# Tail of the attention phase: the last head pair of the last batch handled in two query halves, with its final softmax normalisation moved to VectorE

A Trainium2 kernel in raw Bass, reviewed for correctness before it was run.

## The reference

~~~python
import numpy as np
import jax
import jax.numpy as jnp
def _softmax(x, axis=-1):
    return jax.nn.softmax(x, axis=axis)
def _gelu(x):
    return jax.nn.gelu(x, approximate=True)
def _silu(x):
    return jax.nn.silu(x)
def _sigmoid(x):
    return jax.nn.sigmoid(x)
def _layernorm(x, axis=-1, eps=1e-05):
    m = jnp.mean(x, axis=axis, keepdims=True)
    v = jnp.var(x, axis=axis, keepdims=True)
    return (x - m) / jnp.sqrt(v + eps)
def _scatter_add(tgt, idx, src, axis=0):
    return tgt.at[idx].add(src)
def _segment_sum(src, seg, n):
    return jax.ops.segment_sum(src, seg, n)
kernel_name = 'mk_adaln_d1_jaxref_r8_597daf'
def setup_inputs(seed: int=0):
    np.random.seed(seed)
    _w = jnp.asarray
    def _L0_attn_setup():
        import jax, jax.numpy as jnp
        import numpy as np
        import math
        NUM_BUCKETS = 32
        MAX_DISTANCE = 128
        N_HEAD = 16
        HEAD_DIM = 64
        HIDDEN = 128
        def _rel_buckets(S):
            half = NUM_BUCKETS // 2
            max_exact = half // 2
            coeff = (half - max_exact) / math.log(MAX_DISTANCE / max_exact)
            pos = jnp.arange(S, dtype=jnp.int32)
            rel = pos[None, :] - pos[:, None]
            arel = jnp.abs(rel)
            base = jnp.where(rel > 0, half, 0)
            distant = max_exact + (jnp.log(jnp.maximum(arel, 1).astype(jnp.float32) / max_exact) * coeff).astype(jnp.int32)
            distant = jnp.minimum(distant, half - 1)
            return base + jnp.where(arel < max_exact, arel, distant)
        key = jax.random.key(seed)
        k1, k2, k3, k4 = jax.random.split(key, 4)
        B, S = (2, 256)
        std = 1.0 / math.sqrt(HIDDEN)
        x = jax.random.normal(k1, (B, S, HIDDEN), dtype=jnp.float32)
        emb_weight = jax.random.normal(k2, (NUM_BUCKETS, N_HEAD), dtype=jnp.float32) * 0.5
        qkv_w = jax.random.normal(k3, (3 * N_HEAD * HEAD_DIM, HIDDEN), dtype=jnp.float32) * std
        o_w = jax.random.normal(k4, (HIDDEN, N_HEAD * HEAD_DIM), dtype=jnp.float32) * std
        return {'x': x, 'emb_weight': emb_weight, 'qkv_w': qkv_w, 'o_w': o_w}
    _L0_attn_in = _L0_attn_setup()
    def _L0_ffn_setup():
        import jax, jax.numpy as jnp
        import numpy as np
        NUM_EXPERTS = 160
        TOP_K = 8
        ROUTED_SCALE = 2.5
        HIDDEN = 128
        INTER = 64
        key = jax.random.key(seed)
        ks = jax.random.split(key, 7)
        B, S = (1, 256)
        return {'hidden_states': jax.random.normal(ks[0], (B, S, HIDDEN), dtype=jnp.float32), 'router_w': jax.random.normal(ks[1], (NUM_EXPERTS, HIDDEN), dtype=jnp.float32) * 0.02, 'expert_bias': jnp.zeros((NUM_EXPERTS,), dtype=jnp.float32), 'w_gate': jax.random.normal(ks[2], (NUM_EXPERTS, INTER, HIDDEN), dtype=jnp.float32) * 0.02, 'w_down': jax.random.normal(ks[3], (NUM_EXPERTS, HIDDEN, INTER), dtype=jnp.float32) * 0.02, 'w_gate_shared': jax.random.normal(ks[4], (INTER, HIDDEN), dtype=jnp.float32) * 0.02, 'w_down_shared': jax.random.normal(ks[5], (HIDDEN, INTER), dtype=jnp.float32) * 0.02}
    _L0_ffn_in = _L0_ffn_setup()
    _L0_c = _w((lambda *s: np.random.randn(*s).astype(np.float32) * 0.05)(4, 128))
    _L0_wmod = _w((lambda *s: np.random.randn(*s).astype(np.float32) * 0.05)(128, 6 * 128) * 128 ** (-0.5))
    _d = {'L0_attn_x': _L0_attn_in['x'], 'L0_attn_emb_weight': _L0_attn_in['emb_weight'], 'L0_attn_qkv_w': _L0_attn_in['qkv_w'], 'L0_attn_o_w': _L0_attn_in['o_w'], 'L0_ffn_router_w': _L0_ffn_in['router_w'], 'L0_ffn_expert_bias': _L0_ffn_in['expert_bias'], 'L0_ffn_w_gate': _L0_ffn_in['w_gate'], 'L0_ffn_w_down': _L0_ffn_in['w_down'], 'L0_ffn_w_gate_shared': _L0_ffn_in['w_gate_shared'], 'L0_ffn_w_down_shared': _L0_ffn_in['w_down_shared'], 'L0_c': _L0_c, 'L0_wmod': _L0_wmod}
    _x0 = _d['L0_attn_x']
    _d['L0_attn_x'] = jax.random.normal(jax.random.fold_in(jax.random.key(seed), 1), (4, 512, 128), dtype=_x0.dtype)
    del _x0
    return _d
def reference(L0_attn_x, L0_attn_emb_weight, L0_attn_qkv_w, L0_attn_o_w, L0_ffn_router_w, L0_ffn_expert_bias, L0_ffn_w_gate, L0_ffn_w_down, L0_ffn_w_gate_shared, L0_ffn_w_down_shared, L0_c, L0_wmod):
    def _L0_attn_ref(x, emb_weight, qkv_w, o_w):
        import jax, jax.numpy as jnp
        import numpy as np
        import math
        NUM_BUCKETS = 32
        MAX_DISTANCE = 128
        N_HEAD = 16
        HEAD_DIM = 64
        HIDDEN = 128
        def _rel_buckets(S):
            half = NUM_BUCKETS // 2
            max_exact = half // 2
            coeff = (half - max_exact) / math.log(MAX_DISTANCE / max_exact)
            pos = jnp.arange(S, dtype=jnp.int32)
            rel = pos[None, :] - pos[:, None]
            arel = jnp.abs(rel)
            base = jnp.where(rel > 0, half, 0)
            distant = max_exact + (jnp.log(jnp.maximum(arel, 1).astype(jnp.float32) / max_exact) * coeff).astype(jnp.int32)
            distant = jnp.minimum(distant, half - 1)
            return base + jnp.where(arel < max_exact, arel, distant)
        B, S, D = x.shape
        qkv = x @ qkv_w.T
        qkv = qkv.reshape(B, S, 3, N_HEAD, HEAD_DIM)
        q = qkv[:, :, 0].transpose(0, 2, 1, 3)
        k = qkv[:, :, 1].transpose(0, 2, 1, 3)
        v = qkv[:, :, 2].transpose(0, 2, 1, 3)
        bias = emb_weight[_rel_buckets(S)]
        bias = bias.transpose(2, 0, 1)[None]
        scale = HEAD_DIM ** (-0.5)
        scores = jnp.einsum('bhqd,bhkd->bhqk', q, k) * scale + bias
        attn = jax.nn.softmax(scores, axis=-1)
        a = jnp.einsum('bhqk,bhkd->bhqd', attn, v)
        a = a.transpose(0, 2, 1, 3).reshape(B, S, N_HEAD * HEAD_DIM)
        return a @ o_w.T
    def _L0_ffn_ref(hidden_states, router_w, expert_bias, w_gate, w_down, w_gate_shared, w_down_shared):
        import jax, jax.numpy as jnp
        import numpy as np
        NUM_EXPERTS = 160
        TOP_K = 8
        ROUTED_SCALE = 2.5
        HIDDEN = 128
        INTER = 64
        B, S, H = hidden_states.shape
        x = hidden_states.reshape(-1, H)
        T = x.shape[0]
        logits = x @ router_w.T + expert_bias[None, :]
        probs = jax.nn.sigmoid(logits)
        top_w, top_idx = jax.lax.top_k(probs, TOP_K)
        top_w = top_w / (jnp.sum(top_w, axis=-1, keepdims=True) + 1e-09)
        top_w = top_w * ROUTED_SCALE
        combine = jnp.zeros((T, NUM_EXPERTS), dtype=x.dtype)
        combine = combine.at[jnp.arange(T)[:, None], top_idx].set(top_w)
        h1 = jax.nn.silu(jnp.einsum('th,eih->eti', x, w_gate))
        h1w = h1 * combine.T[:, :, None]
        routed = jnp.einsum('eti,ehi->th', h1w, w_down)
        shared = jax.nn.silu(x @ w_gate_shared.T) @ w_down_shared.T
        return (routed + shared).reshape(B, S, H)
    x = L0_attn_x
    mod = (_silu(L0_c) @ L0_wmod).reshape(L0_c.shape[0], 6, 1, -1)
    sa, ca, ga, sb, cb, gb = (mod[:, 0], mod[:, 1], mod[:, 2], mod[:, 3], mod[:, 4], mod[:, 5])
    ga = (2 * (ga >= 0) - 1) * jnp.maximum(jnp.abs(ga), 0.25)
    gb = (2 * (gb >= 0) - 1) * jnp.maximum(jnp.abs(gb), 0.25)
    h = _layernorm(x, axis=-1) * (1 + ca) + sa
    x = x + ga * _L0_attn_ref(h, L0_attn_emb_weight, L0_attn_qkv_w, L0_attn_o_w)
    h = _layernorm(x, axis=-1) * (1 + cb) + sb
    x = x + gb * _L0_ffn_ref(h, L0_ffn_router_w, L0_ffn_expert_bias, L0_ffn_w_gate, L0_ffn_w_down, L0_ffn_w_gate_shared, L0_ffn_w_down_shared)
    return x
_drawn_inputs = setup_inputs
def setup_inputs(seed=0):
    import zlib
    import numpy as np
    out = dict(_drawn_inputs(seed))
    spreads = {'L0_ffn_expert_bias': (0.0, 0.8)}
    factors = {'L0_attn_emb_weight': 2.717,
     'L0_ffn_router_w': 8.0,
     'L0_ffn_w_gate': 8.0,
     'L0_ffn_w_down': 8.0,
     'L0_ffn_w_gate_shared': 8.0,
     'L0_ffn_w_down_shared': 8.0}
    for name, (base, spread) in spreads.items():
        noise = np.random.default_rng([zlib.crc32(name.encode()), seed]).standard_normal(out[name].shape)
        drawn = base * np.exp(spread * noise) if base else spread * noise
        out[name] = jnp.asarray(drawn.astype(out[name].dtype))
    for name, factor in factors.items():
        out[name] = (out[name] * factor).astype(out[name].dtype)
    return out
~~~

## The kernel before

This version passed the check below.

Parts that the change does not touch are left out, as marked.

~~~python
import math
from contextlib import ExitStack
import numpy as np
import concourse.bass as bass
from concourse import mybir
from concourse.alu_op_type import AluOpType as ALU
F32 = mybir.dt.float32
F32R = mybir.dt.float32r
ACT = mybir.ActivationFunctionType
AX = mybir.AxisListType
P = 128
B, S, D = 4, 512, 128
H, HD = 16, 64
NBUCKET, MAXDIST = 32, 128
E, I, TOPK = 160, 64, 8
ROUTED = 2.5
LN_EPS, SUM_EPS = 1e-5, 1e-9
T = B * S
QT = S // P
NT = T // P
HPAIRS = H // 2
UNITS = 2 * QT
EPAIRS = E // 2
STRIP = 2 * S - P
QKV = 3 * H * HD
HIGH, LOW = 0, 1
PASSES = ((HIGH, HIGH), (HIGH, LOW), (LOW, HIGH))
BANK_PROJ, BANK_S, BANK_T, BANK_O, BANK_Y = 0, 2, 4, 6, 7
BANK_ACC, BANK_G = 0, 4
DEPTH = 4
HALF = T // 2
ROUND = 2 * DEPTH
LAG = 3
def adaln_block(nc, x, emb, qkv_t, o_t, router_t, expert_bias, gate_t_in, down_t, gate_shared_t,
                down_shared_t, c_t, wmod, bucket_onehot, identity, out):
    G = HPAIRS * UNITS
    PAIR_STACKED = 4 * 16
    STACKED = PAIR_STACKED * HPAIRS // 2
    bias_rows = nc.dram_tensor("bias_rows", [H, 2 * S], F32, kind="Internal").ap()
    comb_rows = nc.dram_tensor("comb_rows", [EPAIRS, 2, T], F32, kind="Internal").ap()
    ctx = ExitStack()
    with ctx:
        def sb(name, shape, dt=F32):
            return ctx.enter_context(nc.sbuf_tensor(name, shape, dt))
        def sem(name):
            return ctx.enter_context(nc.semaphore(name))
        ps = ctx.enter_context(nc.psum_tensor("ps", [P, 8, 512], F32))
# ... lines 48 to 54 left out
        PT = sb("PT", [P, 2, 2 * QT * S])
# ... lines 56 to 82 left out
        ebias = sb("ebias", [P, 2])
        values = v_sb[:, :, :, :].rearrange("p a t n -> p (a t n)")
        onehot = work[0:NBUCKET, 0:2 * S]
        row_sb = work[0:H, 2 * S:4 * S]
        xn = work[:, 2048:4096].rearrange("p (n d) -> p n d", d=D)
        qkv_in = work[:, 4096:4096 + QKV]
        h_full = (prob[:, 0, :], work[:, 4096 + QKV:4096 + QKV + S], work[:, 4096 + QKV + S:8192],
                  prob[:, UNITS - 1, :])
        wmod_sb = strips[:, 0:6 * D]
        emb_sb = strips[0:NBUCKET, 6 * D:6 * D + H]
# ... lines 93 to 96 left out
        comb = work[:, 4096:4096 + NT * E].rearrange("p (n e) -> p n e", e=E)
        probsT = prob[:, UNITS - B:UNITS, :]
        probsT2 = prob[0:E - P, 0:B, :]
        cb = strips[:, 0:DEPTH * T].rearrange("p (r t) -> p r t", r=DEPTH)
        combT = strips[:, 8192:8192 + T]
        combT2 = strips[0:E - P, 10240:10240 + T]
        w_in = strips[:, 12288:12288 + DEPTH * 2 * P].rearrange("p (r n) -> p r n", r=DEPTH)
        wT_flat = wT[:, :, :].rearrange("p a n -> p (a n)")
        w_parts = wT_flat[:, 0:DEPTH * 4 * P].rearrange("p (r m n) -> p r m n", r=DEPTH, m=2)
        silu = values.rearrange("p (a n) -> p a n", a=2)
        weighted = work[:, 0:4 * HALF].rearrange("p (a n) -> p a n", n=HALF)
        h_high = stack[:, :, :, :, :].rearrange("p a b c s -> p (a b c s)").rearrange("p (a n) -> p a n", n=HALF)
        h_low = wT_flat[:, 2 * HALF:6 * HALF].rearrange("p (a n) -> p a n", n=HALF)
        hw = prob[:, 0:B, :]
        shared_hidden = (oT[0:I, 0, :], oT[0:I, 1, :], strips[0:I, 13312:13312 + S], strips[0:I, 13312 + S:13312 + 2 * S])
        ld = {n: sem("ld_" + n) for n in ("ident", "c", "wmod", "emb", "onehot", "x0", "x", "qkv0", "qkv1", "ow",
                                          "small", "row", "hcur") + tuple(
            f"strips{n}" for n in range(HPAIRS))}
        sil_done, mod_mm = sem("sil_done"), sem("mod_mm")
        row_mm, row_out = sem("row_mm"), sem("row_out")
        grp_mm, grp_high, grp_used = sem("grp_mm"), sem("grp_high"), sem("grp_used")
        var_done, std_done, xn_done, full_done = sem("var_done"), sem("std_done"), sem("xn_done"), sem("full_done")
        dve_step, s_stats = sem("dve_step"), sem("new_stats")
        w_high, w_split = sem("w_high"), sem("w_split")
        s_qk, s_qkh, s_qkl = sem("qk_projected"), sem("qk_high"), sem("qk_low")
        s_stack = [[sem("stack_even0"), sem("stack_even1")], [sem("stack_odd0"), sem("stack_odd1")]]
        s_s, s_ttr, s_exp, s_t = sem("scores"), sem("biased"), sem("exped"), sem("transposed")
        s_ca, s_cd = sem("copied_by_act"), sem("copied_by_dve")
        s_v, s_vc, s_pv = sem("v_projected"), sem("v_copied"), sem("pv_done")
        s_rinv, s_prob, s_o = sem("sums_inverted"), sem("normalised"), sem("o_copied")
        s_ymm, s_yg, s_ytr, s_x2 = sem("y_added"), sem("y_gated"), sem("y_transposed"), sem("x_updated")
        s_comb_late = sem("combine_late")
        s_first_rows = [sem(f"first_rows_loaded{r}") for r in range(DEPTH)]
        s_aggr, s_var2, s_rstd2, s_half = sem("moments"), sem("variance_eps"), sem("rstd2"), sem("minus_half_set")
        s_back, s_kept = sem("probs_transposed"), sem("top_kept")
        s_lg, s_sig, s_comb, s_ctr, s_cev = (sem("logits"), sem("sigmoid"), sem("combine"),
                                                    sem("comb_transposed"), sem("comb_copied"))
        s_cst = [sem(f"comb_stored{b}") for b in range(B)]
        s_sg, s_ss = sem("shared_gate"), sem("shared_silu")
        s_wi = [sem(f"weights_loaded{r}") for r in range(DEPTH)]
        s_cb = [sem(f"rows_loaded{r}") for r in range(DEPTH)]
        s_wh, s_w = sem("weights_high"), sem("weights_split")
        s_g, s_silu, s_mul, s_d = sem("gated"), sem("silu_done"), sem("weighted"), sem("down_done")
        s_hh, s_hl = sem("weighted_high"), sem("weighted_low")
        s_z, s_ztr, s_fin, s_out = sem("z_done"), sem("z_transposed"), sem("final"), sem("stored")
        QKV_STEPS = (0, 2, 4, 1, 3, 5)
        FIRST_ORDER = (0, 3, 1, 2)
        FIRST_BANKS = (BANK_S, BANK_O, BANK_Y, BANK_T + 1)
        X2_AHEAD = 1
        def copied(b, g):
            return (s_ca if g % 2 == 0 else s_cd), b * (G // 2) + (g // 2 + 1)
        def copy_unit(copy, n, u):
            head, qt = divmod(u, QT)
            dst = PT[:, n % 2, head * QT * S:(head + 1) * QT * S].rearrange("p (k s) -> p k s", s=S)
            return copy(dst[:, :, qt * P:(qt + 1) * P],
                        ps[:, BANK_T + u % 2, :].rearrange("p (k s) -> p k s", s=P))
        NORMED = (BANK_PROJ, BANK_PROJ + 1, BANK_PROJ, BANK_PROJ + 1)
        LOGITS = BANK_S
        PROBS = (BANK_T, BANK_O, BANK_T, BANK_O)
        COMBS = BANK_PROJ
        SHARED_ORDER = (2, 3, 0, 1)
        SHARED = (BANK_G, BANK_G + 1, BANK_ACC + 2, BANK_ACC + 3)
        apart = sem("apart")
        block = ctx.enter_context(nc.Block())
        @block.sync
        def _(sp):
# ... lines 163 to 186 left out
            def stack_pair(b, n):
                par = n % 2
                if n >= 2:
                    sp.wait_ge(s_s, b * G + UNITS * (n - 1))
                    sp.sem_inc(apart, 1)
                projected = b * HPAIRS + (n + 1)
# ... lines 193 to 195 left out
                for head, own, _ in halves:
                    sp.dma_start(stack[own, par, head, :, :].bitcast(F32),
                                 qkH[own, :, :].bitcast(F32)).then_inc(s_stack[par][head], 16)
                sp.wait_ge(s_qkl, projected)
                sp.sem_inc(apart, 1)
                for head, own, other in halves:
                    sp.dma_start(stack[other, par, head, :, :].bitcast(F32),
                                 qk[own, 0:4:3, :].bitcast(F32)).then_inc(s_stack[par][head], 16)
                    sp.dma_start(kLow[par][own, head, :].bitcast(F32),
                                 qkL[own, 1, :].bitcast(F32)).then_inc(s_stack[par][head], 16)
                    sp.dma_start(kLow[par][other, head, :].bitcast(F32),
                                 qkL[own, 1, :].bitcast(F32)).then_inc(s_stack[par][head], 16)
            stack_pair(0, 0)
            load_strips(1)
            stack_pair(0, 1)
            load_strips(2)
            sp.dma_start(woT[:, :, :], o_t.rearrange("(n p) d -> p n d", p=P)).then_inc(ld["ow"], 16)
            stack_pair(0, 2)
            load_strips(3)
# ... lines 215 to 233 left out
            def load_weights(i, r):
                at = i * (DEPTH * P) + r * P
                sp.dma_start(w_in[:, r, 0:P], gate_t_in[:, bass.ds(at, P)]).then_inc(s_wi[r], 16)
                sp.dma_start(w_in[:, r, P:2 * P], down_t[bass.ds(at, P), :]).then_inc(s_wi[r], 16)
            def load_rows(i, r, tokens=slice(0, T), loaded=None):
                for half in range(2):
                    row = comb_rows[bass.ds(i * DEPTH + r, 1), half, tokens]
# ... lines 241 to 267 left out
        def _(pe):
            pe.wait_ge(ld["emb"], 16)
            pe.wait_ge(ld["onehot"], 16)
            for half in range(2):
                nc.tensor.matmul(ps[0:H, BANK_PROJ + half, :], emb_sb, onehot[:, half * 512:(half + 1) * 512],
                                 start=True, stop=True).then_inc(row_mm, 1)
            pe.wait_ge(sil_done, 1)
            pe.wait_ge(ld["wmod"], 16)
# ... lines 276 to 280 left out
            def transpose_first(b):
                pe.wait_ge(xn_done, b + 1)
                for t in range(QT):
                    last = nc.tensor.transpose(ps[:, FIRST_BANKS[b], t * P:(t + 1) * P], xn[:, QT * b + t, :],
                                               ident[:, :])
                last.then_inc(grp_mm, 1)
            def project_qk(b, n):
# ... lines 288 to 292 left out
                if n >= 2:
                    pe.wait_ge(s_vc, b * HPAIRS + n)
                for part in range(2):
                    for k, (a, m) in enumerate(PASSES):
                        last = nc.tensor.matmul(ps[:, BANK_PROJ + part, :],
                                                wT[:, a, part * H * HD + hp * P:part * H * HD + (hp + 1) * P],
                                                hcur[:, m, :], start=k == 0, stop=k == 2)
                last.then_inc(s_qk, 1)
            def project_v(b, i):
                half, hp = i % 2, 2 * (i // 2) % HPAIRS
                pe.wait_ge(s_qkl, b * HPAIRS + max(i + 1, 2))
                for t in (2 * half, 2 * half + 1):
                    for k, (a, m) in enumerate(PASSES):
                        last = nc.tensor.matmul(
                            ps[:, BANK_PROJ + half, (t % 2) * 256:(t % 2 + 1) * 256],
                            hcur[:, a, t * P:(t + 1) * P],
                            wT[:, m, 2 * H * HD + hp * P:2 * H * HD + (hp + 2) * P],
                            start=k == 0, stop=k == 2)
                last.then_inc(s_v, 1)
            def scores(b, n, u):
                head, qt = divmod(u, QT)
                par, g = n % 2, n * UNITS + u
                if qt == 0:
                    pe.wait_ge(s_stack[par][head], b * STACKED + PAIR_STACKED * (n // 2 + 1))
                if g >= 2:
                    pe.wait_ge(s_ttr, b * G + (g - 1))
                nc.tensor.matmul(ps[:, BANK_S + g % 2, :], stack[:, par, head, 0, qt * P:(qt + 1) * P],
                                 stack[:, par, head, 1, :], start=True, stop=False)
                nc.tensor.matmul(ps[:, BANK_S + g % 2, :], stack[:, par, head, 0, qt * P:(qt + 1) * P],
                                 kLow[par][:, head, :], start=False, stop=True).then_inc(s_s, 1)
            def transpose_probs(b, n, u):
                g = UNITS * n + u
                pe.wait_ge(s_prob, b * G + (g + 1))
                if g >= 2:
                    pe.wait_ge(*copied(b, g - 2))
                for kb in range(QT):
                    last = nc.tensor.transpose(ps[:, BANK_T + u % 2, kb * P:(kb + 1) * P],
                                               prob[:, u, kb * P:(kb + 1) * P], ident[:, :])
                last.then_inc(s_t, 1)
            def attend(b, n, kb):
                if kb == 0:
                    for unit in (UNITS - 2, UNITS - 1):
                        pe.wait_ge(*copied(b, UNITS * n + unit))
                    pe.wait_ge(s_vc, b * HPAIRS + (2 * (n // 2) + 2))
                    if n >= 1:
                        pe.wait_ge(s_o, b * HPAIRS + n)
                for head in range(2):
                    last = nc.tensor.matmul(
                        ps[head * HD:(head + 1) * HD, BANK_O, :],
                        v_sb[:, (n // 2) % 2, kb, (n % 2) * P + head * HD:(n % 2) * P + (head + 1) * HD],
                        PT[:, n % 2, (head * QT + kb) * S:(head * QT + kb + 1) * S],
                        start=kb == 0, stop=kb == QT - 1, skip_group_check=True)
                if kb == QT - 1:
                    last.then_inc(s_pv, 1)
            def project_out(b, n):
                hp = n % HPAIRS
                pe.wait_ge(s_o, b * HPAIRS + (n + 1))
                if hp == 0:
                    pe.wait_ge(s_x2, b + (n // HPAIRS + X2_AHEAD))
                nc.tensor.matmul(ps[:, BANK_Y, :], woT[:, hp, :], oT[:, n % 2, :], start=hp == 0,
                                 stop=hp == HPAIRS - 1, skip_group_check=True).then_inc(s_ymm, 1)
            def transpose_y(b):
                pe.wait_ge(s_yg, b + 1)
                for t in range(QT):
                    last = nc.tensor.transpose(ps[:, BANK_Y, t * P:(t + 1) * P], yT[:, t * P:(t + 1) * P], ident[:, :])
                last.then_inc(s_ytr, 1)
            def transpose_normed(b):
                pe.wait_ge(xn_done, B + b + 1)
                if b >= 2:
                    pe.wait_ge(full_done, B + b - 1)
                else:
                    pe.wait_ge(s_vc, B * HPAIRS)
                for t in range(QT):
                    last = nc.tensor.transpose(ps[:, NORMED[b], t * P:(t + 1) * P], xn2[:, QT * b + t, :], ident[:, :])
                last.then_inc(grp_mm, 1)
            def logits(b):
                pe.wait_ge(full_done, B + b + 1)
                pe.wait_ge(s_ttr, B * G)
                if b >= 1:
                    pe.wait_ge(s_sig, 2 * b)
                nc.tensor.matmul(ps[:, LOGITS, :], routerT[:, 0:P], h2[:, b, :], start=True,
                                 stop=True).then_inc(s_lg, 1)
                nc.tensor.matmul(ps[0:E - P, LOGITS + 1, :], routerT[:, P:E], h2[:, b, :], start=True,
                                 stop=True).then_inc(s_lg, 1)
            def pair(b, n, final=False):
                scores(b, n, 0)
                scores(b, n, 1)
                if n >= 2:
                    attend(b, n - 2, 2)
                    attend(b, n - 2, 3)
                if n == 0:
                    project_qk(b, 1)
# ... lines 385 to 401 left out
                if n >= 1:
                    attend(b, n - 1, 0)
                    attend(b, n - 1, 1)
                transpose_probs(b, n, 0)
                transpose_probs(b, n, 1)
                scores(b, n, 6)
                scores(b, n, 7)
                if n == HPAIRS + 1:
                    transpose_y(b)
                if not (final and n >= HPAIRS - 2):
                    project_qk(b, n + 2)
                if final and n == HPAIRS - 1:
                    transpose_normed(0)
                    transpose_normed(1)
                transpose_probs(b, n, 2)
                transpose_probs(b, n, 3)
            transpose_first(0)
            pe.wait_ge(row_out, 2)
            pe.wait_ge(w_split, 2)
            pe.wait_ge(grp_used, 1)
            project_qk(0, 0)
            for b in range(1, B):
                transpose_first(b)
            pair(0, 0)
            pair(0, 1)
            pe.wait_ge(w_split, 6)
            pe.wait_ge(ld["ow"], 16)
            for b in range(B - 1):
                for n in range(2, HPAIRS + 2):
                    pair(b, n)
            for n in range(2, HPAIRS):
                pair(B - 1, n, True)
            attend(B - 1, HPAIRS - 2, 2)
            attend(B - 1, HPAIRS - 2, 3)
            transpose_probs(B - 1, HPAIRS - 1, 4)
            transpose_probs(B - 1, HPAIRS - 1, 5)
            project_out(B - 1, HPAIRS - 2)
            pe.wait_ge(ld["small"], 80)
            logits(0)
            transpose_probs(B - 1, HPAIRS - 1, 6)
            transpose_probs(B - 1, HPAIRS - 1, 7)
            transpose_normed(2)
            for kb in range(QT):
                attend(B - 1, HPAIRS - 1, kb)
            logits(1)
            project_out(B - 1, HPAIRS - 1)
            def transpose_sigmoids(b):
                pe.wait_ge(s_sig, 2 * (b + 1))
                if b == 0:
                    for unit in (UNITS - 2, UNITS - 1):
                        pe.wait_ge(*copied(B - 1, G - UNITS + unit))
                elif b == 1:
                    pe.wait_ge(s_x2, B + X2_AHEAD)
                else:
                    pe.wait_ge(s_kept, b - 1)
                for t in range(QT):
                    at = ps[:, PROBS[b] + t // 2, (t % 2) * E:(t % 2 + 1) * E]
                    nc.tensor.transpose(at[:, 0:P], probsT[:, b, t * P:(t + 1) * P], ident[:, :])
                    last = nc.tensor.transpose(at[:, P:E], probsT2[:, b, t * P:(t + 1) * P], ident[0:E - P, 0:E - P])
                last.then_inc(s_back, 1)
            def transpose_comb(b):
                if b < B - 1:
                    pe.wait_ge(s_comb, b + 1)
                else:
                    pe.wait_ge(s_comb_late, 1)
                if b == 0:
                    pe.wait_ge(full_done, 2 * B)
                else:
                    pe.wait_ge(s_cev, 2 * b)
                bank = COMBS
                for t in range(QT):
                    nc.tensor.transpose(ps[:, bank, t * P:(t + 1) * P], comb[:, QT * b + t, 0:P], ident[:, :])
                for t in range(QT):
                    last = nc.tensor.transpose(ps[0:E - P, bank + 1, t * P:(t + 1) * P], comb[:, QT * b + t, P:E],
                                               ident[:, :])
                last.then_inc(s_ctr, 1)
            def shared_gate(n):
# ... lines 479 to 481 left out
                if n == 2:
                    pe.wait_ge(s_kept, 3)
                nc.tensor.matmul(ps[0:I, SHARED[b], :], wgsT[:, :], h2[:, b, :], start=True,
                                 stop=True).then_inc(s_sg, 1)
            def shared_down(n):
                b = SHARED_ORDER[n]
                pe.wait_ge(s_ss, n + 1)
                nc.tensor.matmul(ps[:, BANK_ACC + b, :], wdsT[:, :], shared_hidden[b], start=True, stop=False,
                                 skip_group_check=True)
            transpose_sigmoids(0)
# ... lines 492 to 523 left out
            def round_of(i, first):
                for k in range(ROUND):
# ... lines 526 to 540 left out
                    if not (first and k < LAG):
                        pe.wait_ge(s_hl, i * ROUND + (k + 1 - LAG))
                        down(k - LAG, False).then_inc(s_d, 1)
            rounds = EPAIRS // DEPTH
            round_of(0, True)
# ... lines 546 to 559 left out
        def _(act):
# ... lines 561 to 565 left out
            def qkv_high(part):
                act.wait_ge(ld[f"qkv{part}"], 16)
                for k in QKV_STEPS[3 * part:3 * part + 3]:
                    nc.scalar.mul(wT[:, HIGH, k * 512:(k + 1) * 512], qkv_in[:, k * 512:(k + 1) * 512],
                                  HD ** -0.5 if k < 2 else 1.0).then_inc(w_high, 1)
            def first_high(n):
                b = FIRST_ORDER[n]
                act.wait_ge(full_done, n + 1)
                nc.scalar.copy(hcur[:, HIGH, :] if b == 0 else hT[:, b, HIGH, :], h_full[b]).then_inc(grp_high, 1)
            deviation(slice(0, QT), 1)
            for half in range(2):
# ... lines 577 to 580 left out
            def qk_high(b, n):
                act.wait_ge(s_qk, b * HPAIRS + (n + 1))
                if n >= 1:
                    for head in range(2):
                        act.wait_ge(s_stack[(n - 1) % 2][head], b * STACKED + PAIR_STACKED * ((n - 1) // 2 + 1))
                nc.scalar.copy(qkH[:, :, :], ps[:, BANK_PROJ:BANK_PROJ + 2, :]).then_inc(s_qkh, 1)
            def exponential(b, n, u):
                act.wait_ge(s_ttr, b * G + (UNITS * n + u + 1))
                nc.scalar.activation(prob[:, u, :], prob[:, u, :], ACT.Exp, bias=nmax[:, u:u + 1],
                                     scale=-1.0, accum_out=rsum[:, u:u + 1]).then_inc(s_exp, 1)
            def copy_probs(b, n, u):
                act.wait_ge(s_t, b * G + (UNITS * n + u + 1))
                if u == 0 and n >= 2:
                    act.wait_ge(s_pv, b * HPAIRS + (n - 1))
                copy_unit(nc.scalar.copy, n, u).then_inc(s_ca, 1)
            def copy_v(b, i):
                act.wait_ge(s_v, b * HPAIRS + (i + 1))
                half = i % 2
                nc.scalar.copy(v_sb[:, (i // 2) % 2, 2 * half:2 * half + 2, :].rearrange("p t n -> p (t n)"),
                               ps[:, BANK_PROJ + half, :]).then_inc(s_vc, 1)
            def pair(b, n, final=False):
                exponential(b, n, 0)
                exponential(b, n, 1)
# ... lines 604 to 638 left out
            def modulate(b):
                act.wait_ge(grp_mm, B + b + 1)
                nc.scalar.activation(h2[:, b, :], ps[:, NORMED[b], :], ACT.Identity, bias=modT[:, 3, b:b + 1],
                                     scale=modT[:, 4, b:b + 1]).then_inc(full_done, 1)
            def sigmoids(b):
                act.wait_ge(s_t, B * G - B + b + 1)
# ... lines 645 to 692 left out
            def round_of(i, first, final):
                for k in range(ROUND):
# ... lines 695 to 700 left out
                    if first and k == 0:
                        copy_comb(3)
                        store_comb(3)
                    if not (first and k == 0):
                        product_high(i, k - 1)
                    if half == 1 and not (final and r >= DEPTH - 2):
                        weights_high(i + (r + 2) // DEPTH, (r + 2) % DEPTH)
            rounds = EPAIRS // DEPTH
# ... lines 709 to 711 left out
            shared_silu(3)
            round_of(0, True, False)
            with act.Fori(1, rounds - 1) as i:
                round_of(i, False, False)
            round_of(rounds - 1, False, True)
            product_high(rounds, -1)
            for b in range(B):
                act.wait_ge(s_d, rounds * ROUND - (b < 2))
                nc.scalar.activation(hw[:, b, :], ps[:, BANK_ACC + b, :], ACT.Copy,
                                     scale=modT[:, 5, b:b + 1]).then_inc(s_z, 1)
        @block.gpsimd
        def _(pool):
            def normalise(b, n, u):
                if u % 2 == 0:
                    pool.wait_ge(s_rinv, b * (G // 2) + (UNITS * n + u) // 2 + 1)
                nc.gpsimd.tensor_scalar(prob[:, u, :], prob[:, u, :], rinv[:, u:u + 1], None,
                                        ALU.mult).then_inc(s_prob, 1)
            def invert_deviation(b):
                tiles = slice(QT * b, QT * (b + 1))
                pool.wait_ge(s_var2, b + 1)
                nc.gpsimd.tensor_tensor(rstd[:, tiles], mv[:, tiles, 1], minus_half[:, :], ALU.pow).then_inc(s_rstd2, 1)
            def scale_comb(b):
                pool.wait_ge(s_kept, b + 1)
                for t in range(QT * b, QT * (b + 1)):
                    last = nc.gpsimd.tensor_scalar(comb[:, t, :], comb[:, t, :], tsum[:, 1, t:t + 1], None, ALU.mult)
                last.then_inc(s_comb, 1)
            nc.gpsimd.memset(minus_half[:, :], -0.5).then_inc(s_half, 1)
            pool.wait_ge(s_half, 1)
            for b in range(B):
                for n in range(HPAIRS):
                    for u in range(UNITS):
                        if b >= 1 and n == 4 and u == 0:
                            invert_deviation(b - 1)
                        normalise(b, n, u)
            invert_deviation(B - 1)
            for b in range(3):
                scale_comb(b)
        @block.vector
        def _(dve):
            steps = [0]
            def then(ins):
                steps[0] += 1
                ins.then_inc(dve_step, 1)
                dve.wait_ge(dve_step, steps[0])
            def statistics(b):
                for t in range(QT):
                    last = nc.vector.bn_stats(stats[:, QT * b + t, :], x_all[:, b, t * D:(t + 1) * D])
                then(last)
                for t in range(QT):
                    last = nc.vector.bn_aggr(mv[:, QT * b + t, :], stats[:, QT * b + t, :])
                return last
            def add_eps(tiles):
                nc.vector.tensor_scalar_add(mv[:, tiles, 1], mv[:, tiles, 1], LN_EPS).then_inc(var_done, 1)
            def invert_deviation(tiles, count):
                dve.wait_ge(std_done, count)
                then(nc.vector.reciprocal(rstd[:, tiles], std[:, tiles]))
            def norm(b, dst):
                for n in range(QT * b, QT * (b + 1)):
                    last = nc.vector.tensor_scalar(dst[:, n, :], x_all[:, b, (n % QT) * D:(n % QT + 1) * D],
                                                   mv[:, n, 0:1], rstd[:, n:n + 1], ALU.subtract, ALU.mult)
                last.then_inc(xn_done, 1)
            def qkv_low(n):
                k = QKV_STEPS[n]
                dve.wait_ge(w_high, n + 1)
                nc.vector.scalar_tensor_tensor(
                    out=wT[:, LOW, k * 512:(k + 1) * 512], in0=qkv_in[:, k * 512:(k + 1) * 512],
                    scalar=HD ** -0.5 if k < 2 else 1.0, in1=wT[:, HIGH, k * 512:(k + 1) * 512].bitcast(F32),
                    op0=ALU.mult, op1=ALU.subtract).then_inc(w_split, 1)
            def modulate(n):
                b = FIRST_ORDER[n]
                dve.wait_ge(grp_mm, b + 1)
                nc.vector.tensor_scalar(h_full[b], ps[:, FIRST_BANKS[b], :], modT[:, 1, b:b + 1], modT[:, 0, b:b + 1],
                                        ALU.mult, ALU.add).then_inc(full_done, 1)
            def modulated_low(n, dst, src):
                dve.wait_ge(grp_high, n + 1)
# ... lines 787 to 821 left out
            def add_bias(b, n, u):
# ... lines 823 to 827 left out
                if n >= 1:
                    dve.wait_ge(s_t, b * G + (g - UNITS + 1))
                dve.sem_inc(apart, 1)
                if u == 0 and b == 0 and n < HPAIRS:
# ... lines 832 to 838 left out
            def copy_probs(b, n, u):
                dve.wait_ge(s_t, b * G + (UNITS * n + u + 1))
                if u == 1 and n >= 2:
                    dve.wait_ge(s_pv, b * HPAIRS + (n - 1))
                copy_unit(nc.vector.tensor_copy, n, u).then_inc(s_cd, 1)
            def invert_sums(b, n, u):
                g = UNITS * n + u
                dve.wait_ge(s_exp, b * G + (g + 2))
                if n >= 1:
                    dve.wait_ge(s_prob, b * G + (g - UNITS + 2))
                nc.vector.reciprocal(rinv[:, u:u + 2], rsum[:, u:u + 2]).then_inc(s_rinv, 1)
            def copy_o(b, n):
                dve.wait_ge(s_pv, b * HPAIRS + (n + 1))
                if n >= 2:
                    dve.wait_ge(s_ymm, b * HPAIRS + (n - 1))
                nc.vector.tensor_copy(oT[:, n % 2, :], ps[:, BANK_O, :]).then_inc(s_o, 1)
            def gate_y(b):
                dve.wait_ge(s_ymm, b * HPAIRS + HPAIRS)
                nc.vector.tensor_scalar(yT[:, :], ps[:, BANK_Y, :], modT[:, 2, bass.ds(b, 1)], None,
                                        ALU.mult).then_inc(s_yg, 1)
            def new_statistics(b):
                dve.wait_ge(s_x2, b + (1 + X2_AHEAD))
# ... lines 861 to 865 left out
            def update_x(b):
                dve.wait_ge(s_ytr, b + 1)
                x_b = x_all[:, bass.ds(b, 1), :].rearrange("p o n -> p (o n)")
                nc.vector.tensor_tensor(x_b, x_b, ps[:, BANK_Y, :], ALU.add).then_inc(s_x2, 1)
            def moments(b):
                dve.wait_ge(s_stats, b + 1)
# ... lines 872 to 878 left out
            def norm2(b):
                dve.wait_ge(s_rstd2, b + 1)
                norm(b, xn2)
            def pair(b, n, final=False):
                add_bias(b, n, 0)
                add_bias(b, n, 1)
# ... lines 885 to 902 left out
                invert_sums(b, n, 2)
                if n == 3 and b >= 1:
                    moments(b - 1)
                add_bias(b, n, 4)
                add_bias(b, n, 5)
                if n == HPAIRS + 1:
                    gate_y(b)
                if n == 0:
                    qkv_low(3)
# ... lines 912 to 914 left out
                invert_sums(b, n, 4)
                if n == 3 and b >= 1:
                    variance_eps(b - 1)
                add_bias(b, n, 6)
                add_bias(b, n, 7)
                if n == 0:
                    first_low(2)
                    first_low(3)
                copy_probs(b, n, 3)
                invert_sums(b, n, 6)
                if not (final and n >= HPAIRS - 2):
                    qk_low(b, n + 2)
                elif n == HPAIRS - 2:
                    norm2(0)
                    norm2(1)
            qk_low(0, 0)
            then(statistics(3))
            add_eps(slice(QT, NT))
            invert_deviation(slice(QT, NT), 2)
            for b in range(1, B):
                norm(b, xn)
            modulate(1)
            pair(0, 0)
            pair(0, 1)
            sign_gates()
            for b in range(B - 1):
                for n in range(2, HPAIRS + 2):
                    pair(b, n)
            for n in range(2, HPAIRS):
                pair(B - 1, n, True)
            copy_o(B - 1, HPAIRS - 2)
            copy_probs(B - 1, HPAIRS - 1, 5)
            norm2(2)
            copy_probs(B - 1, HPAIRS - 1, 7)
            copy_o(B - 1, HPAIRS - 1)
            gate_y(B - 1)
            update_x(B - 1)
            new_statistics(B - 1)
            moments(B - 1)
            variance_eps(B - 1)
            norm2(B - 1)
            def keep_top(b):
                first = QT * b
                tiles = slice(first, first + QT)
                banks = PROBS[b]
                probs = [ps[:, banks + t // 2, (t % 2) * E:(t % 2 + 1) * E] for t in range(QT)]
                dve.wait_ge(s_back, b + 1)
                for t in range(QT):
                    last = nc.vector.max(top8[:, first + t, :], probs[t])
                then(last)
                sums, scales = tsum[:, 0, tiles], tsum[:, 1, tiles]
                def replace(t):
                    return nc.vector.match_replace(comb[:, first + t, :], top8[:, first + t, :], probs[t], 0.0)
                nc.vector.tensor_reduce(sums, top8[:, tiles, :], AX.X, ALU.add).then_inc(dve_step, 1)
                replace(0)
                dve.wait_ge(dve_step, steps[0] + 1)
                nc.vector.tensor_scalar_add(sums, sums, SUM_EPS).then_inc(dve_step, 1)
                replace(1)
                dve.wait_ge(dve_step, steps[0] + 2)
                nc.vector.reciprocal(scales, sums).then_inc(dve_step, 1)
                replace(2)
                dve.wait_ge(dve_step, steps[0] + 3)
                nc.vector.tensor_scalar(scales, scales, ROUTED, None, ALU.mult).then_inc(dve_step, 1)
                steps[0] += 4
                then(replace(3))
# ... lines 980 to 999 left out
            def round_of(i, first, final):
                for k in range(ROUND):
# ... lines 1002 to 1009 left out
                    nc.vector.tensor_tensor(weighted[:, k % 4, :], silu[:, k % 2, :],
                                            cb[:, r, half * HALF:(half + 1) * HALF], ALU.mult).then_inc(s_mul, 1)
                    if not (first and k == 0):
                        product_low(i, k - 1)
# ... lines 1014 to 1047 left out
_LAYOUT = {
# ... lines 1049 to 1061 left out
def kernel(**inputs):
# ... lines 1063 to 1069 left out
    for name, a in given:
        arrays[f"in_{name}"] = a
        args.append(nc.dram_tensor(f"in_{name}", a.shape, mybir.dt.from_np(a.dtype), kind="ExternalInput").ap())
    out = nc.dram_tensor("out_block", (B, S, D), F32, kind="ExternalOutput").ap()
# ... lines 1074 to 1077 left out
~~~

## The change

The change shortens the serial chain at the end of attention, where PE, VectorE and GpSimd wait on each other for the last head pair of the last batch. The PV product, the copy of O, the output projection and the gating of y are each split into two halves of 256 queries, so the first half of the PV product can go ahead while the last probability tiles are still being transposed and copied. The last unit's normalisation moves from GpSimd to VectorE, which has just produced the reciprocal sums, and signals through its own semaphore `s_prob_last`.

~~~diff
--- before.py
+++ after.py
@@ -122,8 +122,9 @@
         s_stack = [[sem("stack_even0"), sem("stack_even1")], [sem("stack_odd0"), sem("stack_odd1")]]
         s_s, s_ttr, s_exp, s_t = sem("scores"), sem("biased"), sem("exped"), sem("transposed")
         s_ca, s_cd = sem("copied_by_act"), sem("copied_by_dve")
         s_v, s_vc, s_pv = sem("v_projected"), sem("v_copied"), sem("pv_done")
+        s_prob_last = sem("last_normalised")
         s_rinv, s_prob, s_o = sem("sums_inverted"), sem("normalised"), sem("o_copied")
         s_ymm, s_yg, s_ytr, s_x2 = sem("y_added"), sem("y_gated"), sem("y_transposed"), sem("x_updated")
         s_comb_late = sem("combine_late")
         s_first_rows = [sem(f"first_rows_loaded{r}") for r in range(DEPTH)]
@@ -321,9 +322,12 @@
                 nc.tensor.matmul(ps[:, BANK_S + g % 2, :], stack[:, par, head, 0, qt * P:(qt + 1) * P],
                                  kLow[par][:, head, :], start=False, stop=True).then_inc(s_s, 1)
             def transpose_probs(b, n, u):
                 g = UNITS * n + u
-                pe.wait_ge(s_prob, b * G + (g + 1))
+                if b == B - 1 and g == G - 1:
+                    pe.wait_ge(s_prob_last, 1)
+                else:
+                    pe.wait_ge(s_prob, b * G + (g + 1))
                 if g >= 2:
                     pe.wait_ge(*copied(b, g - 2))
                 for kb in range(QT):
                     last = nc.tensor.transpose(ps[:, BANK_T + u % 2, kb * P:(kb + 1) * P],
@@ -343,8 +347,31 @@
                         PT[:, n % 2, (head * QT + kb) * S:(head * QT + kb + 1) * S],
                         start=kb == 0, stop=kb == QT - 1, skip_group_check=True)
                 if kb == QT - 1:
                     last.then_inc(s_pv, 1)
+            def attend_last(half):
+                queries = slice(2 * half * P, 2 * (half + 1) * P)
+                n = HPAIRS - 1
+                for unit in (QT + 2 * half, QT + 2 * half + 1):
+                    pe.wait_ge(*copied(B - 1, UNITS * n + unit))
+                if half == 0:
+                    pe.wait_ge(s_vc, B * HPAIRS)
+                    pe.wait_ge(s_o, (B - 1) * HPAIRS + n)
+                for kb in range(QT):
+                    for head in range(2):
+                        at = (head * QT + kb) * S
+                        last = nc.tensor.matmul(
+                            ps[head * HD:(head + 1) * HD, BANK_O, queries],
+                            v_sb[:, (n // 2) % 2, kb, (n % 2) * P + head * HD:(n % 2) * P + (head + 1) * HD],
+                            PT[:, n % 2, at + queries.start:at + queries.stop],
+                            start=kb == 0, stop=kb == QT - 1, skip_group_check=True)
+                last.then_inc(s_pv, 1)
+            def project_last(half):
+                queries = slice(2 * half * P, 2 * (half + 1) * P)
+                n = HPAIRS - 1
+                pe.wait_ge(s_o, (B - 1) * HPAIRS + (n + 1 + half))
+                nc.tensor.matmul(ps[:, BANK_Y, queries], woT[:, n, :], oT[:, n % 2, queries], start=False,
+                                 stop=True, skip_group_check=True).then_inc(s_ymm, 1)
             def project_out(b, n):
                 hp = n % HPAIRS
                 pe.wait_ge(s_o, b * HPAIRS + (n + 1))
                 if hp == 0:
@@ -438,14 +465,15 @@
             project_out(B - 1, HPAIRS - 2)
             pe.wait_ge(ld["small"], 80)
             logits(0)
             transpose_probs(B - 1, HPAIRS - 1, 6)
+            attend_last(0)
             transpose_probs(B - 1, HPAIRS - 1, 7)
             transpose_normed(2)
-            for kb in range(QT):
-                attend(B - 1, HPAIRS - 1, kb)
+            attend_last(1)
             logits(1)
-            project_out(B - 1, HPAIRS - 1)
+            project_last(0)
+            project_last(1)
             def transpose_sigmoids(b):
                 pe.wait_ge(s_sig, 2 * (b + 1))
                 if b == 0:
                     for unit in (UNITS - 2, UNITS - 1):
@@ -741,9 +769,10 @@
                 for n in range(HPAIRS):
                     for u in range(UNITS):
                         if b >= 1 and n == 4 and u == 0:
                             invert_deviation(b - 1)
-                        normalise(b, n, u)
+                        if not (b == B - 1 and n == HPAIRS - 1 and u == UNITS - 1):
+                            normalise(b, n, u)
             invert_deviation(B - 1)
             for b in range(3):
                 scale_comb(b)
         @block.vector
@@ -941,14 +970,27 @@
                 for n in range(2, HPAIRS + 2):
                     pair(b, n)
             for n in range(2, HPAIRS):
                 pair(B - 1, n, True)
+            dve.wait_ge(s_rinv, B * G // 2)
+            nc.vector.tensor_scalar(prob[:, UNITS - 1, :], prob[:, UNITS - 1, :], rinv[:, UNITS - 1:UNITS], None,
+                                    ALU.mult).then_inc(s_prob_last, 1)
             copy_o(B - 1, HPAIRS - 2)
             copy_probs(B - 1, HPAIRS - 1, 5)
             norm2(2)
             copy_probs(B - 1, HPAIRS - 1, 7)
-            copy_o(B - 1, HPAIRS - 1)
-            gate_y(B - 1)
+            for half in range(2):
+                dve.wait_ge(s_pv, (B - 1) * HPAIRS + (HPAIRS + half))
+                if half == 0:
+                    dve.wait_ge(s_ymm, (B - 1) * HPAIRS + (HPAIRS - 2))
+                nc.vector.tensor_copy(oT[:, (HPAIRS - 1) % 2, 2 * half * P:2 * (half + 1) * P],
+                                      ps[:, BANK_O, 2 * half * P:2 * (half + 1) * P]).then_inc(s_o, 1)
+            for half in range(2):
+                dve.wait_ge(s_ymm, (B - 1) * HPAIRS + (HPAIRS + half))
+                last = nc.vector.tensor_scalar(yT[:, 2 * half * P:2 * (half + 1) * P],
+                                               ps[:, BANK_Y, 2 * half * P:2 * (half + 1) * P],
+                                               modT[:, 2, B - 1:B], None, ALU.mult)
+            last.then_inc(s_yg, 1)
             update_x(B - 1)
             new_statistics(B - 1)
             moments(B - 1)
             variance_eps(B - 1)
~~~

## The check

The check is the build for the chip, then a run in the instruction-level simulator with its race detector on. The run must end, and the outputs must be finite and agree with the reference within bounds. The ways it can end:

A. it passes
B. a data race: two accesses to the same memory (SBUF, PSUM or DRAM) that nothing orders, a PSUM bank conflict among them
C. a semaphore race: a wait that different increments can meet, or an increment or clear that is not ordered with a wait and can change what the wait sees
D. deadlock or hang: instructions wait on each other for ever, whether the build finds the cycle, the simulator stops, or the run times out
E. NaN or inf turns up in an output or on the way
F. wrong values: finite, but they differ from the reference by more than the check allows
G. a read of memory that was never written or still holds another tile's data, or an access out of bounds
H. the build refuses the kernel: no space, an operand or instruction that the hardware rules do not allow, or a check of the builder such as low-precision accumulation
I. the chip stops the program with an error

## The review, before the run

**Last normalisation.** VectorE waits `s_rinv >= B * G // 2` = 128. That count is reached by its own `invert_sums(3, 7, 6)`, which itself waited `s_exp >= 256`, so `prob[:, 7, :]` and `rinv[:, 7]` are ready. Pool skips exactly that unit, so `s_prob` ends at 255. Unit 6 (g = 62) waits 192 + 63 = 255, and unit 7 waits `s_prob_last`. The largest `s_prob` wait in `invert_sums` is 248. `sigmoids(3)` overwrites `prob[:, 7]` only after `s_t >= 256`, behind the transpose. Safe.

**PT coverage.** Half 0 reads query tiles 0 and 1 of both heads, which are units 0, 1, 4 and 5. Waiting on units 4 and 5 (`s_ca`, `s_cd` >= 127) covers them, because each engine copies in order. Half 1 waits on units 6 and 7 (128 each). Unit 6 may be written during half 0, but to disjoint columns. ACT and VectorE already interleave PT columns this way in the earlier version. Safe.

**Counts.**
- `s_pv`: 31 after pair 6, then 32 and 33. VectorE waits 32 and 33.
- `s_o`: 31, then 32 and 33. `project_last` waits 32 and 33.
- `s_ymm`: 31, then 32 and 33. The gate waits 32 and 33.
- `s_ymm >= 30` before `oT[:, 1]` is overwritten covers pair 5, its previous reader.
- `s_yg` still rises by one.

**Deadlock.** `attend_last(0)` waits only for values that `project_out(3, 6)`, the unit 6 transpose or the pair 6 attends already needed. The other PE waits keep their order, and `s_prob_last` depends on nothing later in PE. None found.

**Written-bits.** In `attend_last(1)`, `start=kb == 0` clears bits over the whole bank in the quadrants it writes. Half 0 has finished accumulating and its data stay. `project_v` already uses two groups per bank this way. `project_last` uses `start=False` on columns whose bits `project_out` set. Values look right.

**BANK_O while half 1 runs.** This deserves the least trust. All 512 columns of `ps[:, BANK_O, :]` are one 2 KiB bank, so the two query halves share it. After `copy_probs(B - 1, HPAIRS - 1, 7)` raises `s_cd` to 128, PE may start `attend_last(1)`, eight matmuls writing columns 256:512 on all four quadrants.

VectorE next needs `s_pv >= 32`, which `attend_last(0)` gave earlier, and `s_ymm >= 30`. It then reads `ps[:, BANK_O, 0:256]`. PE waits for nothing that follows this read, and the read waits for nothing in `attend_last(1)`. The accesses are unordered and likely simultaneous.

The Trainium skill's PSUM page says a TensorE write against a VectorE read in the same bank and quadrant collides even at disjoint columns, with an error and wrong read data. Disjoint columns therefore do not help.

**BANK_Y, same pattern.** VectorE raises `s_o` to 33 before it gates anything, so `project_last(1)` can write columns 256:512 of BANK_Y. Meanwhile the half 0 gate, released by `s_ymm >= 32`, reads columns 0:256. Nothing orders these either.

The visible code of the earlier version hands over whole banks: `copy_o` waits for the full PV product, the next `attend` waits `s_o`, and `gate_y` waits for all eight projections. The split drops that rule. A pass would require the detector to compare bytes only, not banks.

**Shapes.** Output slices are [64, 256] at partitions 0 and 64, and `modT[:, 2, B - 1:B]` is [P, 1]. Both are legal. One more semaphore fits.

Chances: A 19%, B 70%, C 2%, D 3%, E 1%, F 2%, G 1%, H 1%, I 1%.

Forecast: B

## The result

The version failed with a data race.

~~~text
PsumBankConflict: PSUM bank conflict (core 0): PE WRITE(ps) and the earlier DVE READ(ps) both use PSUM bank 6, partitions 0-31, and nothing orders them: the earlier instruction is DVE instruction #956 and engine PE is only synchronized with DVE instructions through #955. Two engines may not access one 2048-byte PSUM bank within the same 32-partition quadrant at the same time, reads included and whether or not their bytes overlap (here partitions 0-127 on DVE and 0-63 on PE): the bank is one single-ported RAM per partition and the hardware does not arbitrate. On trn2 the NEFF runs to completion and NRT reports TRAINIUM_NC_ERROR_TYPE_PSUM_COLLISION (NRT_EXEC_COMPLETED_WITH_ERR, code 1004), a colliding read can return corrupted data and a colliding Activation or DVE write is mostly dropped; measured for every pairing of a PE write, an Activation read or write and a DVE read or write in one block, clean across quadrants and across banks. Order the two with a semaphore wait, or put them on different banks. (neuron-cc's scheduler fences such pairs, in a pass concourse does not run; Tile serializes the accesses to each PSUM bank.)
Prior Instruction I-8178 : DVE TensorCopy wait:S[y_added]>=30 out=[dt.float32@oT_set+512:[[1024, 128], [1, 256]]] in=[dt.float32@ps_set+3072:[[4096, 128], [1, 256]]]  update:S[o_copied]++1
Current Instruction I-4047 :  PE Matmult wait:S[copied_by_dve]>=128 out=[dt.float32@ps_set+3328:[[4096, 64], [1, 256]]] in=[dt.float32@PT_set+4352:[[8192, 128], [1, 256]], dt.float32@v_sb_set+1152:[[2048, 128], [1, 64]]] start_tensor_calc=True stop_tensor_calc=False tile_size=(128, 64) tile_position=(0, 0) 
~~~

## The repair

A later version passed the same check. Against the failing version:

~~~diff
--- before.py
+++ after.py
@@ -342,31 +342,34 @@
                         pe.wait_ge(s_o, b * HPAIRS + n)
                 for head in range(2):
                     last = nc.tensor.matmul(
                         ps[head * HD:(head + 1) * HD, BANK_O, :],
                         v_sb[:, (n // 2) % 2, kb, (n % 2) * P + head * HD:(n % 2) * P + (head + 1) * HD],
                         PT[:, n % 2, (head * QT + kb) * S:(head * QT + kb + 1) * S],
                         start=kb == 0, stop=kb == QT - 1, skip_group_check=True)
                 if kb == QT - 1:
                     last.then_inc(s_pv, 1)
+            LAST_BANKS = (BANK_PROJ + 1, BANK_O)
             def attend_last(half):
                 queries = slice(2 * half * P, 2 * (half + 1) * P)
                 n = HPAIRS - 1
                 for unit in (QT + 2 * half, QT + 2 * half + 1):
                     pe.wait_ge(*copied(B - 1, UNITS * n + unit))
                 if half == 0:
                     pe.wait_ge(s_vc, B * HPAIRS)
+                    pe.wait_ge(full_done, B + 2)
+                else:
                     pe.wait_ge(s_o, (B - 1) * HPAIRS + n)
                 for kb in range(QT):
                     for head in range(2):
                         at = (head * QT + kb) * S
                         last = nc.tensor.matmul(
-                            ps[head * HD:(head + 1) * HD, BANK_O, queries],
+                            ps[head * HD:(head + 1) * HD, LAST_BANKS[half], queries],
                             v_sb[:, (n // 2) % 2, kb, (n % 2) * P + head * HD:(n % 2) * P + (head + 1) * HD],
                             PT[:, n % 2, at + queries.start:at + queries.stop],
                             start=kb == 0, stop=kb == QT - 1, skip_group_check=True)
                 last.then_inc(s_pv, 1)
             def project_last(half):
                 queries = slice(2 * half * P, 2 * (half + 1) * P)
                 n = HPAIRS - 1
                 pe.wait_ge(s_o, (B - 1) * HPAIRS + (n + 1 + half))
                 nc.tensor.matmul(ps[:, BANK_Y, queries], woT[:, n, :], oT[:, n % 2, queries], start=False,
@@ -972,30 +975,26 @@
             for n in range(2, HPAIRS):
                 pair(B - 1, n, True)
             dve.wait_ge(s_rinv, B * G // 2)
             nc.vector.tensor_scalar(prob[:, UNITS - 1, :], prob[:, UNITS - 1, :], rinv[:, UNITS - 1:UNITS], None,
                                     ALU.mult).then_inc(s_prob_last, 1)
             copy_o(B - 1, HPAIRS - 2)
             copy_probs(B - 1, HPAIRS - 1, 5)
             norm2(2)
             copy_probs(B - 1, HPAIRS - 1, 7)
-            for half in range(2):
+            for half, bank in enumerate((BANK_PROJ + 1, BANK_O)):
                 dve.wait_ge(s_pv, (B - 1) * HPAIRS + (HPAIRS + half))
                 if half == 0:
                     dve.wait_ge(s_ymm, (B - 1) * HPAIRS + (HPAIRS - 2))
                 nc.vector.tensor_copy(oT[:, (HPAIRS - 1) % 2, 2 * half * P:2 * (half + 1) * P],
-                                      ps[:, BANK_O, 2 * half * P:2 * (half + 1) * P]).then_inc(s_o, 1)
-            for half in range(2):
-                dve.wait_ge(s_ymm, (B - 1) * HPAIRS + (HPAIRS + half))
-                last = nc.vector.tensor_scalar(yT[:, 2 * half * P:2 * (half + 1) * P],
-                                               ps[:, BANK_Y, 2 * half * P:2 * (half + 1) * P],
-                                               modT[:, 2, B - 1:B], None, ALU.mult)
-            last.then_inc(s_yg, 1)
+                                      ps[:, bank, 2 * half * P:2 * (half + 1) * P]).then_inc(s_o, 1)
+            dve.wait_ge(s_ymm, B * HPAIRS + 1)
+            nc.vector.tensor_scalar(yT[:, :], ps[:, BANK_Y, :], modT[:, 2, B - 1:B], None, ALU.mult).then_inc(s_yg, 1)
             update_x(B - 1)
             new_statistics(B - 1)
             moments(B - 1)
             variance_eps(B - 1)
             norm2(B - 1)
             def keep_top(b):
                 first = QT * b
                 tiles = slice(first, first + QT)
                 banks = PROBS[b]
~~~

## Which parts matter

Each of these was run through the same check:

- only the part of the repair at lines 351 to 351 (from `def attend_last(half):`) of the failing version: failed with a data race, as before
- only the part of the repair at lines 358 to 358 (from `pe.wait_ge(s_o, (B - 1) * HPAIRS + n)`) of the failing version: failed with a data race, as before
- only the part of the repair at lines 981 to 981 (from `for half in range(2):`) of the failing version: failed with a data race, as before
- the repair without its part at lines 358 to 358 (from `pe.wait_ge(s_o, (B - 1) * HPAIRS + n)`) of the failing version: passed the check
- the repair without its part at lines 363 to 363 (from `ps[head * HD:(head + 1) * HD, BANK_O, queries],`) of the failing version: gave wrong values ("output 0 (4, 512, 128): relative error 1.098e-01 (under 2e-2 is asked for); farthest at (3, 17, 27): -1.686255693435669 for -0.05221372842788696")
- the repair without its part at lines 986 to 992 (from `ps[:, BANK_O, 2 * half * P:2 * (half + 1) * P]).then_inc(s_o, 1)`) of the failing version: failed with a data race, as before

## Why

The fault is that nothing keeps two engines from using one PSUM bank at the same time. `attend_last` gives each half of the queries its own columns but keeps both in `ps[..., BANK_O, queries]`. A bank is 512 fp32 columns per partition, so columns 0:256 and 256:512 lie in the same bank.

The tool's addresses identify the pair.
- **VectorE:** the TensorCopy reads `ps_set+3072` = 6 × 512, which is bank 6, columns 0:256. It writes `oT_set+512` and waits `y_added` >= 30 = 3 × 8 + 6. That is the half 0 trip of the new copy loop.
- **PE:** the Matmult writes `ps_set+3328` = 3072 + 256, which is bank 6, columns 256:512, in 64 partitions. Its PT operand starts at 4352 = 4096 + 256, so n % 2 = 1, kb = 0, head 0, second query half. That is the first matmul of `attend_last(1)`.

Events run as follows. VectorE performs `copy_probs(B - 1, HPAIRS - 1, 7)`, raising `s_cd` to 96 + 32 = 128. Once ACT's `s_ca` stands at 128 too, that increment releases PE into `attend_last(1)`. VectorE's next instruction is the half 0 copy, which waits `s_pv` >= 32, given by `attend_last(0)`, and `s_ymm` >= 30.

Up to the matmuls of `attend_last(1)`, PE waits for nothing that this copy or a later VectorE instruction signals, and the copy waits for nothing in `attend_last(1)`. This agrees with the message: PE is synchronised through VectorE instruction #955, and the reader is #956.

The code has the same pattern in BANK_Y. `s_o` reaches 33 before VectorE gates anything, so `project_last(1)` may write columns 256:512 while the half 0 gate reads 0:256. No run reported that pair on its own.

The repair puts half 0 of the PV product in `LAST_BANKS[0]` = `BANK_PROJ + 1` and half 1 in BANK_O, and the copy loop reads the matching bank. PE then writes bank 6 while VectorE reads bank 1. It also merges the two gates into one that waits `s_ymm >= B * HPAIRS + 1` = 33, after both projections. This separates the real accesses; it does not merely quiet the checker.

The runs of parts show this:
- The `LAST_BANKS` definition alone, the wait change alone and the `enumerate` loop header alone each leave the race. None of them moves an access.
- Without the changed matmul destination, the values are wrong (1.098e-01). VectorE then copies half 0 from bank 1, where `attend_last(0)` never wrote. The farthest error, at batch 3 token 17, lies in the first query half.
- Without lines 986 to 992 the race remains. That part holds both the copy's source bank and the merged gate. With it gone, VectorE still reads BANK_O for half 0, so the run does not separate the BANK_Y pair.
- Without the change at line 358, which adds `full_done, B + 2` and moves the `s_o` wait to half 1, the version passes. The check does not need those lines. Some other order already puts ACT's read of bank 1 in `modulate(1)` first; the ACT order that would explain it lies in lines left out.

The move of the last normalisation to VectorE with `s_prob_last`, the split of the projection and the half-wise copies into `oT` all remain in the passing version. The half-wise copy is one side of the reported pair, but none of these steps fails the check once the halves of the PV product lie in different banks and the gate waits for both projections.

The evidence does not settle whether BANK_Y alone would have failed the check. Moving only the banks and keeping the split gate was not run.

## On a chip

Yes, it would probably do harm. The Trainium skill's page "PSUM — Partial Sum Buffer" reports that a TensorE write and a VectorE read on one bank and quadrant raise `PSUM_COLLISION` (status 1004) even at disjoint columns, and that colliding reads mostly return wrong data, which here would corrupt `oT`. One VectorE instruction releases PE and is directly followed by the colliding copy, so an overlap is likely, but no chip run is shown.

## The review in hindsight

The review was right in letter, place and mechanism. The deciding step was to treat the two column ranges as one resource: "All 512 columns of `ps[:, BANK_O, :]` are one 2 KiB bank, so the two query halves share it." It then found the release of `attend_last(1)` at `s_cd` = 128 and checked both directions for a wait. That pair is exactly the one the tool named, VectorE's half 0 copy against the first matmul of the second half.

It also compared the new code with the earlier hand-over rule, where `copy_o` waits for the full PV product and the next `attend` waits `s_o`.

Its second finding, BANK_Y, follows from the code, and the repair merges that gate, but no run isolates it.

Its "Safe" verdicts on the last normalisation and PT coverage agree with the repair, which keeps those lines and passes. Its counts hold too, though the repair drops the gate's wait for 32. One slip has no effect: `attend_last(0)` also waits `s_cd` >= 127 for unit 5, which none of the steps listed under Deadlock already needed. PE transposes unit 5 earlier and VectorE's copy of it waits for nothing later in PE, so no cycle follows.

## What to carry to other kernels

When a producer and consumer handshake on PSUM is split into column halves to overlap PE with another engine, check the order per bank and 32-partition quadrant, not per byte. For each early read of the first half, look for a wait that keeps the second half's matmuls away from it; if there is none, put the halves in different banks, and check the order against the new bank's other users, or read after both are written. When a half moves to another bank, move the writer and the reader together: in the runs above, moving only the reader gave wrong values and leaving the reader behind left the race.
